# A change to a kernel

A Trainium2 kernel in raw Bass. Each change is traced through the code before it is run; then its result is given, and at the end why.

## The inputs

From the reference program:

~~~python
kernel_name = 'mk_flamingo_gated_d1_seqx_r2_133ca2'
~~~

The reference program's inputs, by name, type and shape:

~~~text
x: float32 [16, 512, 512]
ctx_1024: float32 [16, 512, 512]
mask_SxS2_bk0: bool [512, 512]
g_xattn: float32 [1]
g_ffn: float32 [1]
L0_xattn_Wq: float32 [512, 16, 32]
L0_xattn_Wk: float32 [512, 4, 32]
L0_xattn_Wv: float32 [512, 4, 32]
L0_xattn_Wo: float32 [128, 512]
L0_ffn_gate_w: float32 [512, 8]
L0_ffn_gate_b: float32 [8]
L0_ffn_w1: float32 [8, 512, 2048]
L0_ffn_b1: float32 [8, 2048]
L0_ffn_w2: float32 [8, 2048, 512]
L0_ffn_b2: float32 [8, 512]
~~~

## The kernel

This version passes the check below. Parts that the changes do not touch are left out, as marked.

~~~python
from contextlib import ExitStack
import numpy as np
import concourse.bass as bass
from concourse import mybir
ALU = mybir.AluOpType
ACT = mybir.ActivationFunctionType
AX = mybir.AxisListType
F32 = mybir.dt.float32
F32R = mybir.dt.float32r
I32 = mybir.dt.int32
U32 = mybir.dt.uint32
U8 = mybir.dt.uint8
P = 128
BATCHES, S, D = 16, 512, 512
TOKENS = BATCHES * S
NT = S // P
ND = D // P
QH, KVH, HD = 16, 4, 32
G = QH // KVH
PARTS = P // HD
UNITS = NT * KVH
E, TOP_K, FF = 8, 2, 2048
NF = FF // P
CAP = int(1.25 * TOKENS / E)
CT = CAP // P
ROWS = TOKENS + CAP
EPS = 1e-5
SCALE = float(HD) ** -0.5
MASKED = -3.0e38
FAR = 65536.0
def since(eng, sem, count, passed=None):
    if isinstance(count, int):
        if count > 0:
            eng.wait_ge(sem, count)
    else:
        eng.wait_ge(sem, count)
        if passed is not None:
            eng.sem_inc(passed, 1)
def product(nc, out, w_hi, w_lo, x_hi, x_lo, start, stop):
    nc.tensor.matmul(out, w_lo, x_hi, start=start, stop=False)
    nc.tensor.matmul(out, w_hi, x_lo, start=False, stop=False)
    return nc.tensor.matmul(out, w_hi, x_hi, start=False, stop=stop)
def attention_phase(nc, a):
    with ExitStack() as ctx:
        def sb(name, shape, dt=F32):
            return ctx.enter_context(nc.sbuf_tensor(name, shape, dt))
        def ps(name, shape):
            return ctx.enter_context(nc.psum_tensor(name, shape, F32))
        def sem(name):
            return ctx.enter_context(nc.semaphore(name))
# ... lines 51 to 57 left out
        unused = sb("unused", [P, E * CT, 2], I32)
# ... lines 59 to 86 left out
        row_sum = sb("row_sum", [P, UNITS])
        pT_sb = sb("pT_sb", [P, 2, S])
        inv_sum = sb("inv_sum", [P, KVH])
# ... lines 90 to 105 left out
        before = sb("before", [P, E])
        prior = sb("prior", [P, NT, E])
# ... lines 108 to 115 left out
        slot_i = sb("slot_i", [P, TOP_K, NT], I32)
        token_f = sb("token_f", [P, NT])
        info = sb("info", [P, TOP_K, NT, 2], I32)
        score_ps = ps("score_ps", [P, 2, S])
        pT_ps = ps("pT_ps", [P, 2, S])
        a_ps = ps("a_ps", [P, 2, S])
        y_ps = ps("y_ps", [P, S])
        o_bank = ps("o_bank", [P, S])
        o_ps, oT_ps, logit_ps = o_bank[:, 0:P], y_ps[:, 0:P], y_ps[:, 0:E]
        passed = sem("passed")
        kv_in = sem("kv_in")
        wq_in = sem("wq_in")
        rest_in = sem("rest_in")
        consts_set = sem("consts_set")
        tanh_set = sem("tanh_set")
        prepared = sem("prepared")
        prep_step = sem("prep_step")
        slots_cleared = sem("slots_cleared")
        padded = sem("padded")
        x_in = sem("x_in")
        ctx_in = sem("ctx_in")
        k_out = sem("k_out")
        q_out = sem("q_out")
        k_stacked = sem("k_stacked")
# ... lines 140 to 142 left out
        xn2_out = [sem(f"xn2_out{i}") for i in range(2)]
        routed = sem("routed")
        stats_set = sem("stats_set")
        aggr_set = sem("aggr_set")
# ... lines 147 to 153 left out
        exped = sem("exped")
        turned = sem("turned")
        pT_even = sem("pT_even")
        pT_odd = sem("pT_odd")
        weighed = sem("weighed")
        inv_set = sem("inv_set")
        o_set = sem("o_set")
# ... lines 161 to 173 left out
        gate_step = sem("gate_step")
# ... lines 175 to 179 left out
        A_STEPS = [("c", 0), ("c", 1), ("c", 2), ("c", 3), ("k", 0), ("v", 0),
                   ("x", 0), ("x", 1), ("x", 2), ("x", 3), ("q", 0)]
        NA = len(A_STEPS)
        LO_AT = {j: n for n, j in enumerate(j for j, (what, _) in enumerate(A_STEPS) if what != "v")}
        NLO = len(LO_AT)
        J_K, J_V, J_Q = 4, 5, 10
        LOADS = 6
        NCONST = 13
        PREPARE_AT = {J_K: "kv", J_Q - 3: "q", NA: "rest"}
        GD, GP = 11, 5
        RING = [("A", 0), ("A", 1), ("X", 1), ("A", 2), ("A", 3), ("A", 4), ("A", 5), ("X", 2), ("A", 6),
                ("A", 7), ("A", 8), ("A", 9), ("X", 3), ("A", 10), ("X", 0), ("R", 0)]
        assert len(RING) % 2 == 0
        def ring_bank(user):
            return a_ps[:, RING.index(user) % 2]
        def ring_free(eng, user, b):
            r = RING.index(user)
            while True:
                r -= 2
                what, k = RING[r % len(RING)]
# ... lines 200 to 212 left out
        k_parked, q_parked = (nc.dram_tensor(n, [2, P, S], F32, kind="Internal").ap() for n in ("k_parts", "q_parts"))
# ... lines 214 to 218 left out
        def bodies(emit, eng):
            emit(-1, 1, False, False, True)
            emit(0, 0, True, False, True)
            with eng.Fori(0, (BATCHES - 4) // 2) as i:
                emit(i * 2 + 1, 1, True, True, True)
                emit(i * 2 + 2, 0, True, True, True)
            emit(BATCHES - 3, 1, True, True, True)
            emit(BATCHES - 2, 0, True, True, True)
            emit(BATCHES - 1, 1, True, True, False)
            emit(BATCHES, 0, False, True, False)
        def due(slot, b, par, main, prev, n, first, every=1):
            for at, bb, pp, live in ((slot, b, par, main), (slot + UNITS, b - 1, 1 - par, prev)):
                k, rest = divmod(at - first, every)
                if live and rest == 0 and 0 <= k < n:
                    return k, bb, pp
            return None
        block = ctx.enter_context(nc.Block())
        @block.sync
        def _(sp):
# ... lines 238 to 246 left out
                     (g_raw[:, 0:1], a["g_xattn"].partition_broadcast(P)),
                     (g_raw[:, 1:2], a["g_ffn"].partition_broadcast(P))]
            assert len(loads) == LOADS
            for to, of in loads:
                sp.dma_start(to, of).then_inc(rest_in, 16)
            sp.wait_ge(consts_set, NCONST)
            sp.dma_start(a["slot_table"].rearrange("(n p) c -> p n c", p=P), unused[:]).then_inc(slots_cleared, 16)
            def emit(b, par, main, prev, nxt):
                n = b + 1
                for s in range(UNITS):
                    if isinstance(b, int) and b == 0 and s < (ROWS - TOKENS) // P:
                        sp.dma_start(out_t[TOKENS // P + s], zeros[:]).then_inc(padded, 16)
                        sp.dma_start(tab_t[TOKENS // P + s], zeros[:]).then_inc(padded, 16)
                    if s == 5 and nxt and not (isinstance(n, int) and n == BATCHES - 1):
                        since(sp, a_made, n * NA + 4, passed)
                        sp.dma_start(ctx_sb[:], c_v[n + 1]).then_inc(ctx_in, 16)
                    if s == 6 and nxt and not (isinstance(n, int) and n == BATCHES - 1):
                        since(sp, xn_set, n * NT + NT, passed)
                        sp.dma_start(x_sb[:], x_v[n + 1]).then_inc(x_in, 16)
                    if s == J_K + 1 and nxt:
                        park(n, k_parked, k_flat, J_K, k_out, k_stacked)
                    if s == J_K + 2 and nxt:
                        stack(n, k_stack[1 - par], k_parked, (0, 1, 0, 1), k_out, k_stacked)
                    if s == J_Q + 1 and nxt:
                        park(n, q_parked, q_flat, J_Q, q_out, q_stacked)
                    if s == J_Q + 2 and nxt:
                        stack(n, q_stack[1 - par], q_parked, (0, 0, 1, 1), q_out, q_stacked)
                    if it := due(s, b, par, main, prev, NT, 5, 4):
                        q, bb, _ = it
                        since(sp, x2_set, bb * NT + q - 1, passed)
                        sp.dma_start(x_again[:, q % 2], x_t[bb * NT + q]).then_inc(again_in[q % 2], 16)
                    if it := due(s, b, par, main, prev, NT, 11, 4):
                        q, bb, _ = it
                        since(sp, x2_set, bb * NT + q + 1, passed)
                        sp.dma_start(out_t[bb * NT + q], x2[:, q % 2]).then_inc(x2_out[q % 2], 16)
                    if it := due(s, b, par, main, prev, NT, 13, 4):
                        q, bb, _ = it
                        since(sp, xn2_set, bb * NT + q + 1, passed)
                        sp.dma_start(tab_t[bb * NT + q], xn2[:, q % 2]).then_inc(xn2_out[q % 2], 16)
            def park(n, to, of, j, out, stacked):
                since(sp, stacked, n * (PARTS * 16), passed)
                since(sp, a_hi, n * NA + j + 1, passed)
                since(sp, a_lo, n * NLO + LO_AT[j] + 1, passed)
                for part in range(2):
                    sp.dma_start(to[part], of[part][:].bitcast(F32)).then_inc(out, 16)
            def stack(n, to, of, parts, out, stacked):
                since(sp, out, (n + 1) * 32, passed)
                for g, part in enumerate(parts):
                    sp.dma_start(to[g * HD:(g + 1) * HD].bitcast(F32),
                                 of[part].rearrange("(h p) s -> p h s", p=HD)).then_inc(stacked, 16)
            bodies(emit, sp)
            sp.wait_ge(padded, 16 * 2 * ((ROWS - TOKENS) // P))
            for i in range(2):
                sp.wait_ge(x2_out[i], 16 * BATCHES * NT // 2)
                sp.wait_ge(xn2_out[i], 16 * BATCHES * NT // 2)
        @block.gpsimd
        def _(pool):
            nc.gpsimd.memset(ident[:], 0.0).then_inc(consts_set, 1)
            pool.wait_ge(consts_set, 1)
            nc.gpsimd.affine_select(out=ident[:], in_=ident[:], compare_op=ALU.not_equal, fill=1.0, base=0,
                                    pattern=[[-1, P]], channel_multiplier=1).then_inc(consts_set, 1)
            nc.gpsimd.memset(minus_half[:], -0.5).then_inc(consts_set, 1)
            nc.gpsimd.memset(unused[:], 0).then_inc(consts_set, 1)
            nc.gpsimd.memset(upto[:], 1.0).then_inc(consts_set, 1)
            nc.gpsimd.memset(zeros[:], 0.0).then_inc(consts_set, 1)
            nc.gpsimd.memset(ones[:], 1.0).then_inc(consts_set, 1)
            nc.gpsimd.memset(before[:], 0.0).then_inc(consts_set, 1)
            nc.gpsimd.iota(expert_no[:], [[1, E]], base=0, channel_multiplier=0,
                           allow_small_or_imprecise_dtypes=True).then_inc(consts_set, 1)
            nc.gpsimd.iota(slot_base[:], [[CAP, E]], base=-1, channel_multiplier=0,
                           allow_small_or_imprecise_dtypes=True).then_inc(consts_set, 1)
            nc.gpsimd.iota(token_f[:], [[P, NT]], base=0, channel_multiplier=1,
                           allow_small_or_imprecise_dtypes=True).then_inc(consts_set, 1)
            pool.wait_ge(consts_set, 11)
            nc.gpsimd.affine_select(out=upto[:], in_=upto[:], compare_op=ALU.is_ge, fill=0.0, base=0,
                                    pattern=[[1, P]], channel_multiplier=-1).then_inc(consts_set, 1)
            nc.gpsimd.iota(unused[:, :, 0].rearrange("p (e t) -> p e t", e=E), [[0, E], [P, CT]], base=TOKENS,
                           channel_multiplier=1).then_inc(consts_set, 1)
            def layernorm_scale(r, sh, mean, var, half, chain, done):
                nc.gpsimd.tensor_scalar(r, var, EPS, None, ALU.add).then_inc(chain, 1)
                nc.gpsimd.tensor_scalar(sh, mean, -1.0, None, ALU.mult).then_inc(chain, 1)
                since(pool, chain, done + 2, passed)
                nc.gpsimd.tensor_tensor(r, r, half, ALU.pow).then_inc(chain, 1)
                since(pool, chain, done + 3, passed)
                nc.gpsimd.tensor_tensor(sh, sh, r, ALU.mult).then_inc(chain, 1)
                since(pool, chain, done + 4, passed)
            def emit(b, par, main, prev, nxt):
                n = b + 1
                for s in range(UNITS):
# ... lines 336 to 355 left out
                    if it := due(s, b, par, main, prev, 1, 28):
# ... lines 357 to 363 left out
                        for t in range(NT):
                            nc.gpsimd.tensor_tensor(prior[:, t + 1] if t < NT - 1 else before[:], prior[:, t],
                                                    either[:, t], ALU.add)\
                                .then_inc(before_step, 1)
                            since(pool, before_step, bb * NT + t + 1, passed)
                    if it := due(s, b, par, main, prev, 1, 30):
                        _, bb, _ = it
                        since(pool, gate_step, (bb + 1) * GD + 6, passed)
                        for k in range(TOP_K):
                            nc.gpsimd.tensor_copy(info[:, k, :, 0], token_f[:]).then_inc(info_step, 1)
                        nc.gpsimd.tensor_scalar(info[:, 0, :, 1].bitcast(F32), share[:], g_tanh[:, 1:2], None,
                                                ALU.mult).then_inc(info_step, 1)
                        nc.gpsimd.tensor_tensor(ratio[:], ratio[:], share[:], ALU.mult).then_inc(gate_pool, 1)
                        since(pool, gate_pool, bb * GP + 4, passed)
                        nc.gpsimd.tensor_scalar(info[:, 1, :, 1].bitcast(F32), ratio[:], g_tanh[:, 1:2], None,
                                                ALU.mult).then_inc(info_step, 1)
                        since(pool, info_step, bb * 4 + 4, passed)
                        nc.gpsimd.tensor_scalar(token_f[:], token_f[:], float(S), None, ALU.add).then_inc(gate_pool, 1)
                    if it := due(s, b, par, main, prev, 1, 31):
                        _, bb, _ = it
                        since(pool, gate_step, (bb + 1) * GD + GD, passed)
                        if isinstance(bb, int) and bb == 0:
                            pool.wait_ge(slots_cleared, 16)
                        for k in range(TOP_K):
                            for t in range(NT):
                                nc.gpsimd.indirect_dma_start(
                                    out=a["slot_table"], out_offset=bass.IndirectOffsetOnAxis(
                                        ap=slot_i[:, k, t:t + 1], axis=0),
                                    in_=info[:, k, t, :], in_offset=None,
                                    bounds_check=E * CAP - 1, oob_is_err=False).then_inc(routed, 16)
                        since(pool, routed, (bb + 1) * (TOP_K * NT * 16), passed)
            bodies(emit, pool)
        @block.scalar
        def _(act):
            def emit(b, par, main, prev, nxt):
                n = b + 1
                for s in range(UNITS):
                    if it := due(s, b, par, main, prev, UNITS, 1):
                        u, bb, _ = it
                        act.wait_ge(masked, bb * UNITS + u + 1)
                        nc.scalar.activation(probs[:, u % 4], probs[:, u % 4], ACT.Exp, bias=row_min[:, u % 4],
                                             scale=-1.0, accum_out=row_sum[:, u:u + 1]).then_inc(exped, 1)
                    if isinstance(b, int) and b < 0 and s == NA:
                        act.wait_ge(rest_in, 16 * LOADS)
                        nc.scalar.activation(g_tanh[:], g_raw[:], ACT.Tanh).then_inc(tanh_set, 1)
                    if nxt and s < NA:
                        what, k = A_STEPS[s]
                        bank = ring_bank(("A", s))
                        act.wait_ge(a_made, n * NA + s + 1)
                        if what in "cx":
                            since(act, a_made, (n - 1) * NA + (J_V if what == "c" else J_Q) + 1)
                            to = (cT if what == "c" else xT)[0][:, k]
                        elif what == "v":
                            to = v_sb[1 - par][:].rearrange("p t e -> p (t e)")
                        else:
                            since(act, k_out if what == "k" else q_out, n * 32)
                            to = (k_flat if what == "k" else q_flat)[0][:]
                        nc.scalar.activation(to, bank, ACT.Copy).then_inc(a_hi, 1)
                    if it := due(s, b, par, main, prev, NT, 8, 4):
                        q, bb, _ = it
                        act.wait_ge(oT_made, bb * NT + q + 1)
                        since(act, y_made, bb * NT + q)
                        nc.scalar.activation(oT_hi[:], oT_ps, ACT.Copy).then_inc(oT_hi_set, 1)
                    if it := due(s, b, par, main, prev, NT, 13, 4):
                        q, bb, pp = it
                        act.wait_ge(xn2T_made, bb * NT + q + 1)
                        since(act, logits_made, bb * NT + q)
                        nc.scalar.activation(xn2T[:].rearrange("p c t -> p (c t)"), ring_bank(("X", q)), ACT.Copy)\
                            .then_inc(xn2T_set, 1)
                    if (it := due(s, b, par, main, prev, UNITS, 2)) and it[0] % 2 == 1:
                        u, bb, _ = it
                        act.wait_ge(turned, bb * UNITS + u + 1)
                        since(act, weighed, bb * UNITS + u - 1)
                        nc.scalar.activation(pT_sb[:, 1], pT_ps[:, 1], ACT.Copy).then_inc(pT_odd, 1)
                    if it := due(s, b, par, main, prev, 1, 29):
                        _, bb, _ = it
                        act.wait_ge(gate_pool, bb * GP + 3)
                        nc.scalar.activation(ratio[:], gap[:], ACT.Exp).then_inc(ratio_set, 1)
            bodies(emit, act)
        @block.vector
        def _(dve):
            prep = [0]
            def then(ins):
                prep[0] += 1
                ins.then_inc(prep_step, 1)
                dve.wait_ge(prep_step, prep[0])
            def split(*parts):
                for raw, hi, lo in parts:
                    last = nc.vector.tensor_copy(hi[:], raw[:])
                then(last)
                for raw, hi, lo in parts:
                    last = nc.vector.tensor_tensor(lo[:], raw[:], hi[:].bitcast(F32), ALU.subtract)
                return last
            def prepare(step):
# ... lines 458 to 468 left out
                else:
                    dve.wait_ge(tanh_set, 1)
                    dve.wait_ge(rest_in, 16 * LOADS)
                    then(nc.vector.tensor_scalar(wo_raw[:], wo_raw[:], g_tanh[:, 0:1], None, ALU.mult))
                    split((wo_raw, wo_hi, wo_lo)).then_inc(gate_step, GD)
                    nc.vector.tensor_scalar(mask_bias[:], mask_u8[:], 1.0, -MASKED, ALU.subtract, ALU.mult)\
                        .then_inc(prepared, 1)
                    dve.wait_ge(prepared, 3)
                    dve.wait_ge(consts_set, NCONST)
            def emit(b, par, main, prev, nxt):
                n = b + 1
                for s in range(UNITS):
                    if it := due(s, b, par, main, prev, NT, 7, 4):
                        q, bb, _ = it
                        m = bb * NT + q
                        dve.wait_ge(weighed, bb * UNITS + 4 * q + 4)
                        since(dve, oT_made, m)
                        nc.vector.reciprocal(inv_sum[:], row_sum[:, 4 * q:4 * q + 4]).then_inc(inv_set, 1)
                        dve.wait_ge(inv_set, m + 1)
                        nc.vector.tensor_tensor(
                            o_sb[:].rearrange("p (h e) -> p h e", h=KVH),
                            o_ps.rearrange("p (h e) -> p h e", h=KVH),
                            inv_sum[:].unsqueeze(2).to_broadcast([P, KVH, HD]), ALU.mult).then_inc(o_set, 1)
                    if it := due(s, b, par, main, prev, NT, 10, 4):
                        q, bb, _ = it
                        m = bb * NT + q
# ... lines 495 to 498 left out
                        nc.vector.tensor_tensor(x2[:, q % 2], y_ps[:], x_again[:, q % 2], ALU.add).then_inc(x2_set, 1)
                    if isinstance(b, int) and b < 0 and s in PREPARE_AT:
                        prepare(PREPARE_AT[s])
                    if main:
# ... lines 503 to 507 left out
                    if nxt and s in LO_AT:
                        what, k = A_STEPS[s]
                        hi, lo = {"c": cT, "x": xT, "k": k_flat, "q": q_flat}[what]
                        if what in "cx":
                            hi, lo = hi[:, k], lo[:, k]
                        else:
                            hi, lo = hi[:], lo[:]
                        dve.wait_ge(a_hi, n * NA + s + 1)
                        nc.vector.tensor_tensor(lo, ring_bank(("A", s)), hi.bitcast(F32), ALU.subtract)\
                            .then_inc(a_lo, 1)
                    if it := due(s, b, par, main, prev, NT, 8, 4):
                        q, bb, _ = it
                        dve.wait_ge(oT_hi_set, bb * NT + q + 1)
                        nc.vector.tensor_tensor(oT_lo[:], oT_ps, oT_hi[:].bitcast(F32), ALU.subtract)\
                            .then_inc(oT_lo_set, 1)
                    if nxt and 1 <= s <= NT:
                        since(dve, stats_set, n * NT + s, passed)
                        since(dve, ln_step, n * 4, passed)
                        nc.vector.bn_aggr(mean_var[:, s - 1], stats[:, s - 1]).then_inc(aggr_set, 1)
                    if it := due(s, b, par, main, prev, NT, 10, 4):
                        q, bb, _ = it
                        dve.wait_ge(x2_set, bb * NT + q + 1)
                        nc.vector.bn_stats(stats2[:], x2[:, q % 2]).then_inc(stats2_set, 1)
                    if (it := due(s, b, par, main, prev, UNITS, 2)) and it[0] % 2 == 0:
                        u, bb, _ = it
                        dve.wait_ge(turned, bb * UNITS + u + 1)
                        since(dve, weighed, bb * UNITS + u - 1)
                        nc.vector.tensor_copy(pT_sb[:, 0], pT_ps[:, 0]).then_inc(pT_even, 1)
                    if it := due(s, b, par, main, prev, NT, 15, 4):
                        q, bb, _ = it
                        dve.wait_ge(logits_made, bb * NT + q + 1)
                        nc.vector.tensor_tensor(logits[:, q], logit_ps, gate_b[:], ALU.add).then_inc(logits_set, 1)
                    if it := due(s, b, par, main, prev, NT, 10, 4):
                        q, bb, _ = it
                        m = bb * NT + q
# ... lines 543 to 548 left out
                    if it := due(s, b, par, main, prev, 1, 27):
# ... lines 550 to 559 left out
                        dve.wait_ge(gate_step, g + 2)
                        nc.vector.tensor_copy(best_f[:], best_no[:, :, 0:TOP_K]).then_inc(gate_step, 1)
                        dve.wait_ge(gate_step, g + 3)
                        for k in range(TOP_K):
# ... lines 564 to 567 left out
                    if it := due(s, b, par, main, prev, 1, 30):
                        _, bb, _ = it
                        g = (bb + 1) * GD
                        dve.wait_ge(ratio_set, bb + 1)
                        nc.vector.tensor_scalar(denom[:], ratio[:], 1.0, None, ALU.add).then_inc(gate_step, 1)
                        dve.wait_ge(gate_step, g + 5)
                        nc.vector.reciprocal(share[:], denom[:]).then_inc(gate_step, 1)
                    if it := due(s, b, par, main, prev, 1, 31):
                        _, bb, _ = it
# ... lines 577 to 585 left out
                        dve.wait_ge(gate_step, g + 8)
                        for k in range(TOP_K):
                            last = nc.vector.tensor_tensor(picked[:, k], chosen[:, k], slot_e[:], ALU.mult)
                        last.then_inc(gate_step, 1)
                        dve.wait_ge(gate_step, g + 9)
                        nc.vector.tensor_reduce(slot_f[:], picked[:], AX.X, ALU.add).then_inc(gate_step, 1)
                        dve.wait_ge(gate_step, g + 10)
                        nc.vector.tensor_copy(slot_i[:], slot_f[:]).then_inc(gate_step, 1)
            bodies(emit, dve)
        @block.tensor
        def _(pe):
            pe.wait_ge(consts_set, 2)
            def turn(to, of):
                return nc.tensor.transpose(to, of, ident[:])
            def prepare(n, par, j):
                what, k = A_STEPS[j]
# ... lines 602 to 611 left out
                else:
                    through = 4 if what in "kv" else 10
                    pe.wait_ge(a_hi, n * NA + through)
                    pe.wait_ge(a_lo, n * NLO + sum(i < through for i in LO_AT))
                    w_hi, w_lo = w_split[what]
# ... lines 617 to 628 left out
            def emit(b, par, main, prev, nxt):
                n = b + 1
                for s in range(UNITS):
                    if isinstance(b, int) and b < 0 and s < NA and A_STEPS[s][0] in "kq":
                        pe.wait_ge(prepared, 1 if A_STEPS[s][0] == "k" else 2)
                    if isinstance(b, int) and b == 0 and s == 0:
                        pe.wait_ge(prepared, 3)
                        pe.wait_ge(consts_set, NCONST)
                    if main:
                        q, h = divmod(s, KVH)
# ... lines 639 to 642 left out
                        nc.tensor.matmul(score_ps[:, s % 2], q_stack[par][:, h, q * P:(q + 1) * P], k_stack[par][:, h],
                                         start=True, stop=True).then_inc(scored, 1)
                    if nxt and s < NA:
                        prepare(n, 1 - par, s)
                    if it := due(s, b, par, main, prev, UNITS, 2):
                        u, bb, _ = it
                        pe.wait_ge(exped, bb * UNITS + u + 1)
                        since(pe, pT_odd if u % 2 else pT_even, bb * (UNITS // 2) + u // 2)
                        for t in range(NT):
                            last = turn(pT_ps[:, u % 2, t * P:(t + 1) * P], probs[:, u % 4, t * P:(t + 1) * P])
                        last.then_inc(turned, 1)
                    if it := due(s, b, par, main, prev, NT, 8, 4):
                        q, bb, _ = it
                        m = bb * NT + q
                        pe.wait_ge(o_set, m + 1)
                        since(pe, x2_set, m)
                        since(pe, logits_set, m - 1)
                        turn(oT_ps, o_sb[:]).then_inc(oT_made, 1)
                    if it := due(s, b, par, main, prev, NT, 9, 4):
                        q, bb, _ = it
                        m = bb * NT + q
                        pe.wait_ge(oT_hi_set, m + 1)
                        pe.wait_ge(oT_lo_set, m + 1)
                        product(nc, y_ps[:], oT_hi[:], oT_lo[:], wo_hi[:], wo_lo[:], True, True).then_inc(y_made, 1)
                    if it := due(s, b, par, main, prev, NT, 13, 4):
                        q, bb, pp = it
# ... lines 669 to 674 left out
                    if it := due(s, b, par, main, prev, NT, 15, 4):
# ... lines 676 to 678 left out
                        y_count = bb * NT + q + 2
                        pe.wait_ge(x2_set, min(y_count, BATCHES * NT) if isinstance(y_count, int) else y_count)
                        for c in range(ND):
                            last = nc.tensor.matmul(logit_ps, xn2T[:, c], gate_w[:, c],
# ... lines 683 to 692 left out
                    if it := due(s, b, par, main, prev, UNITS, 3):
                        u, bb, pp = it
                        q, h = divmod(u, KVH)
                        pe.wait_ge(pT_odd if u % 2 else pT_even, bb * (UNITS // 2) + u // 2 + 1)
                        if u == 0:
                            pe.wait_ge(a_hi, bb * NA + J_V + 1)
                        if h == 0:
                            since(pe, o_set, bb * NT + q)
# ... lines 701 to 706 left out
def expert_phase(nc, a):
    with ExitStack() as ctx:
        def sb(name, shape, dt=F32):
            return ctx.enter_context(nc.sbuf_tensor(name, shape, dt))
        def ps(name, shape):
            return ctx.enter_context(nc.psum_tensor(name, shape, F32))
        def sem(name):
            return ctx.enter_context(nc.semaphore(name))
        BLOCKS = [(0, 4), (4, 7), (7, 10)]
        NB = len(BLOCKS)
        STEPS = NB * NF
        WIDE = max(t1 - t0 for t0, t1 in BLOCKS)
# ... lines 719 to 722 left out
        x_rows = sb("x_rows", [P, 2, D])
# ... lines 724 to 728 left out
        y_sb = sb("y_sb", [P, WIDE, D])
# ... lines 730 to 732 left out
        take = sb("take", [P, CT, 2], I32)
# ... lines 734 to 736 left out
        t_ps = ps("t_ps", [P, 2, D])
        passed = sem("passed2")
# ... lines 739 to 742 left out
        b2_in = sem("b2_in")
        take_in = sem("take_in")
        give_in = sem("give_in")
        staged_in = [sem(f"staged_in{i}") for i in range(2)]
        w_hi_set = sem("w_hi_set")
        w_lo_set = sem("w_lo_set")
        gathered = [sem(f"gathered{i}") for i in range(2)]
        x_turned = sem("x_turned")
        xT_hi_set = sem("xT2_hi_set")
        xT_lo_set = sem("xT2_lo_set")
        h_made = sem("h_made")
        h_set = sem("h_set")
        h_lo_set = sem("h_lo_set")
        stepped = sem("stepped")
# ... lines 757 to 763 left out
        def block_of(t):
            return next(i for i, (t0, t1) in enumerate(BLOCKS) if t0 <= t < t1)
        TURNS = {4: (0, 7), 7: (0, 8), 10: (0, 9), 19: (1, 0), 22: (1, 1), 25: (1, 2), 28: (1, 3),
                 35: (1, 4), 38: (1, 5), 41: (1, 6)}
        EARLY = BLOCKS[0][1]
        AHEAD = 3
        def turn_at(g, e, first, last):
            if first and 1 <= g < 4:
                return e, EARLY + g - 1
            if g in TURNS:
                later, t = TURNS[g]
                if not (later and last):
                    return e + later, t
            return None
        def refills_at(g, e, first, last):
            if first and g + AHEAD < NF:
                return e, g + AHEAD
            if not first and g < 2:
                return e, NF - 2 + g
            if not last and g >= STEPS - NF + 2:
                return e + 1, g - (STEPS - NF + 2)
            return None
        def experts(emit, eng):
            emit(0, True, False)
            with eng.Fori(1, E - 1) as e:
                emit(e, False, False)
            emit(E - 1, False, True)
        def uses(i, e, blk):
            return e * sum(i < t1 - t0 for t0, t1 in BLOCKS) + sum(i < t1 - t0 for t0, t1 in BLOCKS[:blk])
        block = ctx.enter_context(nc.Block())
        @block.sync
        def _(sp):
            def stage(e, f):
                since(sp, w_lo_set, e * NF + f - 1, passed)
                sp.dma_start(staged[:, f % 2, 0:D].rearrange("p (c m) -> p c m", c=ND), w1_v[e, f])\
                    .then_inc(staged_in[f % 2], 16)
                sp.dma_start(staged[:, f % 2, D:2 * D], w2_v[e, f]).then_inc(staged_in[f % 2], 16)
            sp.dma_start(take[:], slots_v[0]).then_inc(take_in, 16)
            stage(0, 0)
            stage(0, 1)
            sp.dma_start(b1_rows[:], a["b1"].rearrange("e (f m) -> (e f) m", m=P)).then_inc(b1_in, 16)
            stage(0, 2)
            def emit(e, first, last):
                for g in range(STEPS):
                    if g == 3:
                        for i in range(WIDE):
                            since(sp, added[i], uses(i, e, 0) * 16, passed)
                        sp.dma_start(give[:], slots_v[e]).then_inc(give_in, 16)
                        since(sp, y_set, e * CT, passed)
                        sp.dma_start(b2[:], a["b2"][e].partition_broadcast(P)).then_inc(b2_in, 16)
                    if g == 6 and not last:
                        for i in range(2):
                            since(sp, gathered[i], (e + 1) * (CT // 2 * 16), passed)
                        sp.dma_start(take[:], slots_v[e + 1]).then_inc(take_in, 16)
                    if of := refills_at(g, e, first, last):
                        stage(*of)
            experts(emit, sp)
            for i in range(WIDE):
                sp.wait_ge(added[i], uses(i, E, 0) * 16)
        @block.gpsimd
        def _(pool):
            nc.gpsimd.memset(ident[:], 0.0).then_inc(ident_set, 1)
            pool.wait_ge(ident_set, 1)
            nc.gpsimd.affine_select(out=ident[:], in_=ident[:], compare_op=ALU.not_equal, fill=1.0, base=0,
                                    pattern=[[-1, P]], channel_multiplier=1).then_inc(ident_set, 1)
            def gather(e, t):
                since(pool, take_in, (e + 1) * 16, passed)
                since(pool, x_turned, e * CT + t - 1, passed)
                nc.gpsimd.indirect_dma_start(
                    out=x_rows[:, t % 2], out_offset=None, in_=a["xn2_table"],
                    in_offset=bass.IndirectOffsetOnAxis(ap=take[:, t, 0:1], axis=0)).then_inc(gathered[t % 2], 16)
            for t in range(EARLY + 2):
                gather(0, t)
            def emit(e, first, last):
                for g in range(STEPS):
                    if of := turn_at(g, e, first, last):
                        ee, t = of
                        if t + 2 < CT:
                            gather(ee, t + 2)
                        elif not last:
                            gather(ee + 1, t + 2 - CT)
                    if g % NF == 2 and (g > 2 or not first):
                        scatter_block(*((e, g // NF - 1) if g > 2 else (e - 1, NB - 1)))
            def scatter_block(e, blk):
                t0, t1 = BLOCKS[blk]
                since(pool, give_in, (e + 1) * 16, passed)
                if blk == 0:
                    for i in range(WIDE):
                        since(pool, added[i], uses(i, e, 0) * 16, passed)
                for i in range(t1 - t0):
                    since(pool, y_weighed, e * CT + t0 + i + 1, passed)
                    nc.gpsimd.indirect_dma_start(
                        out=a["out"], out_offset=bass.IndirectOffsetOnAxis(ap=give[:, t0 + i, 0:1], axis=0),
                        in_=y_sb[:, i], in_offset=None, compute_op=ALU.add).then_inc(added[i], 16)
            experts(emit, pool)
            scatter_block(E - 1, NB - 1)
        @block.scalar
        def _(act):
            act.wait_ge(b1_turned, 1)
            nc.scalar.activation(b1T[:], t_ps[:, 1, 0:P], ACT.Copy).then_inc(b1_set, 1)
            def x_high(e, t):
                act.wait_ge(x_turned, e * CT + t + 1)
                since(act, h_made, (e - 1) * STEPS + NF * (block_of(t) + 1))
                nc.scalar.activation(xT_hi[:, t].rearrange("p c t -> p (c t)"), t_ps[:, t % 2], ACT.Copy)\
                    .then_inc(xT_hi_set, 1)
            def w_high(e, f):
                act.wait_ge(staged_in[f % 2], (e * (NF // 2) + f // 2 + 1) * 32)
                since(act, stepped, (e - 1) * STEPS + (NB - 1) * NF + f + 1)
                nc.scalar.activation(w_hi[:, f], staged[:, f % 2], ACT.Copy).then_inc(w_hi_set, 1)
            def weigh_block(e, blk):
                t0, t1 = BLOCKS[blk]
                act.wait_ge(give_in, (e + 1) * 16)
                for i in range(t1 - t0):
                    act.wait_ge(y_set, e * CT + t0 + i + 1)
                    nc.scalar.activation(y_sb[:, i], y_sb[:, i], ACT.Copy,
                                         scale=give[:, t0 + i, 1:2].bitcast(F32)).then_inc(y_weighed, 1)
            for t in range(4):
                x_high(0, t)
            for f in range(AHEAD):
                w_high(0, f)
            def emit(e, first, last):
                for g in range(STEPS):
                    blk, f = divmod(g, NF)
                    n = (BLOCKS[blk][1] - BLOCKS[blk][0]) * P
                    since(act, h_made, e * STEPS + g + 1, passed)
                    since(act, stepped, e * STEPS + g - 1, passed)
                    bias = b1T[:, bass.ds(e * NF + f, 1)]
                    nc.scalar.activation(h[:, g % 2, 0:n], h_ps[:, g % 2, 0:n], ACT.Relu, bias=bias)
                    nc.scalar.activation(h_hi[:, g % 2, 0:n], h_ps[:, g % 2, 0:n], ACT.Relu, bias=bias)\
                        .then_inc(h_set, 1)
                    if of := turn_at(g, e, first, last):
                        x_high(*of)
                    if of := refills_at(g, e, first, last):
                        w_high(*of)
                    if f == 1 and (g > 1 or not first):
                        weigh_block(*((e, blk - 1) if blk else (e - 1, NB - 1)))
            experts(emit, act)
            weigh_block(E - 1, NB - 1)
        @block.vector
        def _(dve):
            def x_low(e, t):
                dve.wait_ge(xT_hi_set, e * CT + t + 1)
                nc.vector.tensor_tensor(xT_lo[:, t].rearrange("p c t -> p (c t)"), t_ps[:, t % 2],
                                        xT_hi[:, t].rearrange("p c t -> p (c t)").bitcast(F32), ALU.subtract)\
                    .then_inc(xT_lo_set, 1)
            def w_low(e, f):
                dve.wait_ge(w_hi_set, e * NF + f + 1)
                nc.vector.tensor_tensor(w_lo[:, f], staged[:, f % 2], w_hi[:, f].bitcast(F32), ALU.subtract)\
                    .then_inc(w_lo_set, 1)
            def bias_block(e, blk):
                t0, t1 = BLOCKS[blk]
                dve.wait_ge(b2_in, (e + 1) * 16)
                for i in range(t1 - t0):
                    if t0 + i < t1 - 1:
                        dve.wait_ge(y_made, e * (CT - NB) + t0 - blk + i + 1)
                    else:
                        dve.wait_ge(stepped, e * STEPS + (blk + 1) * NF)
                    since(dve, added[i], uses(i, e, blk) * 16)
                    nc.vector.tensor_tensor(y_sb[:, i], y_ps[:, i], b2[:], ALU.add).then_inc(y_set, 1)
            for t in range(4):
                x_low(0, t)
            for f in range(AHEAD):
                w_low(0, f)
            def emit(e, first, last):
                for g in range(STEPS):
                    blk, f = divmod(g, NF)
                    n = (BLOCKS[blk][1] - BLOCKS[blk][0]) * P
                    dve.wait_ge(h_set, e * STEPS + g + 1)
                    nc.vector.tensor_tensor(h_lo[:, g % 2, 0:n], h[:, g % 2, 0:n], h_hi[:, g % 2, 0:n].bitcast(F32),
                                            ALU.subtract).then_inc(h_lo_set, 1)
                    if of := turn_at(g, e, first, last):
                        x_low(*of)
                    if of := refills_at(g, e, first, last):
                        w_low(*of)
                    if f == 0 and (g > 0 or not first):
                        bias_block(*((e, blk - 1) if blk else (e - 1, NB - 1)))
            experts(emit, dve)
            bias_block(E - 1, NB - 1)
        @block.tensor
        def _(pe):
            pe.wait_ge(ident_set, 2)
            pe.wait_ge(b1_in, 16)
            nc.tensor.transpose(t_ps[:, 1, 0:P], b1_rows[:], ident[:]).then_inc(b1_turned, 1)
            pe.wait_ge(b1_set, 1)
            def turn(e, t):
                pe.wait_ge(gathered[t % 2], (e * (CT // 2) + t // 2 + 1) * 16)
                since(pe, xT_lo_set, e * CT + t - 1)
                for c in range(ND):
                    last = nc.tensor.transpose(t_ps[:, t % 2, c * P:(c + 1) * P], x_rows[:, t % 2, c * P:(c + 1) * P],
                                               ident[:])
                last.then_inc(x_turned, 1)
            def first_product(e, g):
                blk, f = divmod(g, NF)
                t0, t1 = BLOCKS[blk]
                if blk == 0:
                    pe.wait_ge(w_lo_set, e * NF + f + 1)
                if f == 0:
                    pe.wait_ge(xT_lo_set, e * CT + t1)
                since(pe, h_set, e * STEPS + g - 1)
                for c in range(ND):
                    w = slice(c * P, (c + 1) * P)
                    last = product(nc, h_ps[:, g % 2, 0:(t1 - t0) * P], w_hi[:, f, w], w_lo[:, f, w],
                                   xT_hi[:, t0:t1, c], xT_lo[:, t0:t1, c], c == 0, c == ND - 1)
                last.then_inc(h_made, 1)
            def second_product(e, g):
                blk, f = divmod(g, NF)
                t0, t1 = BLOCKS[blk]
                pe.wait_ge(h_lo_set, e * STEPS + g + 1)
                for i in range(t1 - t0):
                    if f == 0:
                        b0, b1 = BLOCKS[blk - 1]
                        since(pe, y_set, (e if blk else e - 1) * CT + min(b0 + i + 1, b1))
                    t = slice(i * P, (i + 1) * P)
                    last = product(nc, y_ps[:, i], h_hi[:, g % 2, t], h_lo[:, g % 2, t],
                                   w_hi[:, f, D:2 * D], w_lo[:, f, D:2 * D], f == 0, f == NF - 1)
                    if f == NF - 1 and i < t1 - t0 - 1:
                        last.then_inc(y_made, 1)
                last.then_inc(stepped, 1)
            for t in range(EARLY):
                turn(0, t)
            def emit(e, first, last):
                for g in range(STEPS):
                    first_product(e, g)
                    if of := turn_at(g, e, first, last):
                        turn(*of)
                    if g > 0:
                        second_product(e, g - 1)
                    elif not first:
                        second_product(e - 1, STEPS - 1)
            experts(emit, pe)
            second_product(E - 1, STEPS - 1)
TABLE_KIND = "Internal"
def build(nc, a):
    attention_phase(nc, a)
    expert_phase(nc, a)
_INS = {"x": "x", "ctx": "ctx_1024", "mask": "mask_SxS2_bk0", "g_xattn": "g_xattn", "g_ffn": "g_ffn",
# ... lines 1000 to 1002 left out
def kernel(**inputs):
# ... lines 1004 to 1007 left out
    for name, of in _INS.items():
        v = np.ascontiguousarray(inputs[of])
        arrays[f"in_{name}"] = v
        a[name] = nc.dram_tensor(f"in_{name}", v.shape, mybir.dt.from_np(v.dtype), kind="ExternalInput").ap()
    a["out"] = nc.dram_tensor("out_rows", [ROWS, D], F32, kind="ExternalOutput").ap()
    a["xn2_table"] = nc.dram_tensor("xn2_table", [ROWS, D], F32, kind=TABLE_KIND).ap()
    a["slot_table"] = nc.dram_tensor("slot_table", [E * CAP, 2], I32, kind=TABLE_KIND).ap()
# ... lines 1015 to 1018 left out
~~~

## The check

Each version is built for the chip and then run in the instruction-level simulator with its race detector on. The run must end, and the outputs must be finite and agree with the reference within bounds. A version can fail by a data race, a semaphore race, a deadlock, NaN or inf, wrong values, a read of memory that it has not written, or a refusal by the build. The simulator fills memory that was never written with NaN and refuses most reads of bytes that still belong to an earlier tile. The race detector takes semaphore waits and drains, with what follows from them, as order. Queue order serves between TensorE's matmuls and transposes, except in the row-tile case below; on another engine it does not order a compute instruction's write after an earlier compute instruction's read, whatever the distance. It also counts as data races, when nothing orders them, two engines on one PSUM bank and 32-partition quadrant, reads included; two matmuls from different row tiles of one tiling mode into one bank and quadrant; and two Pool instructions in which different Q7 cores both read or both write the same 16 partitions, the cores being counted from each operand's start partition. A wait on an engine's compute instruction covers its earlier compute instructions. Most reads of SBUF or PSUM bytes last written under another tensor's name are refused, padding included.

## Change 1, to the kernel above

~~~diff
--- before.py
+++ after.py
@@ -185,7 +185,7 @@
         J_K, J_V, J_Q = 4, 5, 10
         LOADS = 6
         NCONST = 13
-        PREPARE_AT = {J_K: "kv", J_Q - 3: "q", NA: "rest"}
+        PREPARE_AT = {1: "kv", J_K: "q", NA: "rest"}
         GD, GP = 11, 5
         RING = [("A", 0), ("A", 1), ("X", 1), ("A", 2), ("A", 3), ("A", 4), ("A", 5), ("X", 2), ("A", 6),
                 ("A", 7), ("A", 8), ("A", 9), ("X", 3), ("A", 10), ("X", 0), ("R", 0)]
@@ -369,6 +369,7 @@
                     if it := due(s, b, par, main, prev, 1, 30):
                         _, bb, _ = it
                         since(pool, gate_step, (bb + 1) * GD + 6, passed)
+                        since(pool, routed, bb * (TOP_K * NT * 16), passed)
                         for k in range(TOP_K):
                             nc.gpsimd.tensor_copy(info[:, k, :, 0], token_f[:]).then_inc(info_step, 1)
                         nc.gpsimd.tensor_scalar(info[:, 0, :, 1].bitcast(F32), share[:], g_tanh[:, 1:2], None,
@@ -391,8 +392,8 @@
                                         ap=slot_i[:, k, t:t + 1], axis=0),
                                     in_=info[:, k, t, :], in_offset=None,
                                     bounds_check=E * CAP - 1, oob_is_err=False).then_inc(routed, 16)
-                        since(pool, routed, (bb + 1) * (TOP_K * NT * 16), passed)
             bodies(emit, pool)
+            pool.wait_ge(routed, BATCHES * (TOP_K * NT * 16))
         @block.scalar
         def _(act):
             def emit(b, par, main, prev, nxt):
@@ -430,11 +431,11 @@
                         since(act, logits_made, bb * NT + q)
                         nc.scalar.activation(xn2T[:].rearrange("p c t -> p (c t)"), ring_bank(("X", q)), ACT.Copy)\
                             .then_inc(xn2T_set, 1)
-                    if (it := due(s, b, par, main, prev, UNITS, 2)) and it[0] % 2 == 1:
+                    if (it := due(s, b, par, main, prev, UNITS, 2)) and it[0] % 2 == 0:
                         u, bb, _ = it
                         act.wait_ge(turned, bb * UNITS + u + 1)
                         since(act, weighed, bb * UNITS + u - 1)
-                        nc.scalar.activation(pT_sb[:, 1], pT_ps[:, 1], ACT.Copy).then_inc(pT_odd, 1)
+                        nc.scalar.activation(pT_sb[:, 0], pT_ps[:, 0], ACT.Copy).then_inc(pT_even, 1)
                     if it := due(s, b, par, main, prev, 1, 29):
                         _, bb, _ = it
                         act.wait_ge(gate_pool, bb * GP + 3)
@@ -482,9 +483,8 @@
                         q, bb, _ = it
                         m = bb * NT + q
                         dve.wait_ge(weighed, bb * UNITS + 4 * q + 4)
+                        dve.wait_ge(inv_set, m + 1)
                         since(dve, oT_made, m)
-                        nc.vector.reciprocal(inv_sum[:], row_sum[:, 4 * q:4 * q + 4]).then_inc(inv_set, 1)
-                        dve.wait_ge(inv_set, m + 1)
                         nc.vector.tensor_tensor(
                             o_sb[:].rearrange("p (h e) -> p h e", h=KVH),
                             o_ps.rearrange("p (h e) -> p h e", h=KVH),
@@ -520,6 +520,11 @@
                         dve.wait_ge(oT_hi_set, bb * NT + q + 1)
                         nc.vector.tensor_tensor(oT_lo[:], oT_ps, oT_hi[:].bitcast(F32), ALU.subtract)\
                             .then_inc(oT_lo_set, 1)
+                    if it := due(s, b, par, main, prev, NT, 6, 4):
+                        q, bb, _ = it
+                        dve.wait_ge(exped, bb * UNITS + 4 * q + 4)
+                        since(dve, o_set, bb * NT + q)
+                        nc.vector.reciprocal(inv_sum[:], row_sum[:, 4 * q:4 * q + 4]).then_inc(inv_set, 1)
                     if nxt and 1 <= s <= NT:
                         since(dve, stats_set, n * NT + s, passed)
                         since(dve, ln_step, n * 4, passed)
@@ -528,11 +533,11 @@
                         q, bb, _ = it
                         dve.wait_ge(x2_set, bb * NT + q + 1)
                         nc.vector.bn_stats(stats2[:], x2[:, q % 2]).then_inc(stats2_set, 1)
-                    if (it := due(s, b, par, main, prev, UNITS, 2)) and it[0] % 2 == 0:
+                    if (it := due(s, b, par, main, prev, UNITS, 2)) and it[0] % 2 == 1:
                         u, bb, _ = it
                         dve.wait_ge(turned, bb * UNITS + u + 1)
                         since(dve, weighed, bb * UNITS + u - 1)
-                        nc.vector.tensor_copy(pT_sb[:, 0], pT_ps[:, 0]).then_inc(pT_even, 1)
+                        nc.vector.tensor_copy(pT_sb[:, 1], pT_ps[:, 1]).then_inc(pT_odd, 1)
                     if it := due(s, b, par, main, prev, NT, 15, 4):
                         q, bb, _ = it
                         dve.wait_ge(logits_made, bb * NT + q + 1)
@@ -747,6 +752,7 @@
         w_hi_set = sem("w_hi_set")
         w_lo_set = sem("w_lo_set")
         gathered = [sem(f"gathered{i}") for i in range(2)]
+        first_in = sem("first_in")
         x_turned = sem("x_turned")
         xT_hi_set = sem("xT2_hi_set")
         xT_lo_set = sem("xT2_lo_set")
@@ -788,6 +794,8 @@
             with eng.Fori(1, E - 1) as e:
                 emit(e, False, False)
             emit(E - 1, False, True)
+        def gathers_to(e, t):
+            return e * (CT // 2) + t // 2 + 1 - EARLY // 2
         def uses(i, e, blk):
             return e * sum(i < t1 - t0 for t0, t1 in BLOCKS) + sum(i < t1 - t0 for t0, t1 in BLOCKS[:blk])
         block = ctx.enter_context(nc.Block())
@@ -813,7 +821,7 @@
                         sp.dma_start(b2[:], a["b2"][e].partition_broadcast(P)).then_inc(b2_in, 16)
                     if g == 6 and not last:
                         for i in range(2):
-                            since(sp, gathered[i], (e + 1) * (CT // 2 * 16), passed)
+                            since(sp, gathered[i], gathers_to(e, CT - 2 + i) * 16, passed)
                         sp.dma_start(take[:], slots_v[e + 1]).then_inc(take_in, 16)
                     if of := refills_at(g, e, first, last):
                         stage(*of)
@@ -832,7 +840,12 @@
                 nc.gpsimd.indirect_dma_start(
                     out=x_rows[:, t % 2], out_offset=None, in_=a["xn2_table"],
                     in_offset=bass.IndirectOffsetOnAxis(ap=take[:, t, 0:1], axis=0)).then_inc(gathered[t % 2], 16)
-            for t in range(EARLY + 2):
+            pool.wait_ge(take_in, 16)
+            for t in range(EARLY):
+                nc.gpsimd.indirect_dma_start(
+                    out=y_sb[:, t], out_offset=None, in_=a["xn2_table"],
+                    in_offset=bass.IndirectOffsetOnAxis(ap=take[:, t, 0:1], axis=0)).then_inc(first_in, 16)
+            for t in range(EARLY, EARLY + 2):
                 gather(0, t)
             def emit(e, first, last):
                 for g in range(STEPS):
@@ -945,11 +958,15 @@
             pe.wait_ge(b1_in, 16)
             nc.tensor.transpose(t_ps[:, 1, 0:P], b1_rows[:], ident[:]).then_inc(b1_turned, 1)
             pe.wait_ge(b1_set, 1)
-            def turn(e, t):
-                pe.wait_ge(gathered[t % 2], (e * (CT // 2) + t // 2 + 1) * 16)
+            def turn(e, t, early=False):
+                if early:
+                    pe.wait_ge(first_in, EARLY * 16)
+                else:
+                    pe.wait_ge(gathered[t % 2], gathers_to(e, t) * 16)
                 since(pe, xT_lo_set, e * CT + t - 1)
                 for c in range(ND):
-                    last = nc.tensor.transpose(t_ps[:, t % 2, c * P:(c + 1) * P], x_rows[:, t % 2, c * P:(c + 1) * P],
+                    last = nc.tensor.transpose(t_ps[:, t % 2, c * P:(c + 1) * P],
+                                               (y_sb[:, t] if early else x_rows[:, t % 2])[:, c * P:(c + 1) * P],
                                                ident[:])
                 last.then_inc(x_turned, 1)
             def first_product(e, g):
@@ -980,7 +997,7 @@
                         last.then_inc(y_made, 1)
                 last.then_inc(stepped, 1)
             for t in range(EARLY):
-                turn(0, t)
+                turn(0, t, early=True)
             def emit(e, first, last):
                 for g in range(STEPS):
                     first_product(e, g)
~~~

### Trace

1. The diff, hunk by hunk.
 - `PREPARE_AT`: weight preparation on VectorE moves from s=4 and s=7 to s=1 and s=4 of the b=-1 body.
 - Pool slot 30: a new wait on `routed` for bb*128. Slot 31 loses its wait for (bb+1)*128, and a final wait for 16*128 follows the bodies.
 - `pT_sb[:,0]`/`pT_ps[:,0]`/`pT_even` go to ScalarE, and index 1/`pT_odd` to VectorE.
 - The `inv_sum` reciprocal moves from slot 7 to slot 6 and waits on `exped` and `o_set`.
 - Expert phase: new semaphore `first_in`, and `gathers_to`, which lowers the `gathered` targets by 2 per parity.
 - Tiles 0..3 of expert 0 are gathered into `y_sb[:, t]` and turned from there.

2. `PREPARE_AT`. TensorE waits `prepared` >= 1 at s=4 and >= 2 at s=10, and the rest step needs 3. The order kv, q, rest is kept, so the counts mean the same. "rest" stays at s=11, where ScalarE issues `tanh_set`. Does the earlier kv step block something it needs? The weight loads come from the sync queue, and the printed part of that queue has only a `consts_set` wait ahead of its bodies. The inner lines of `prepare` are left out, so nothing is claimed about them. The printed waits form no cycle.

3. ScalarE even copy. At u=0 it waits `turned` bb*16+1 and `weighed` bb*16-1, meaning that units up to 14 of the earlier batch are weighed. That covers the last reader of `pT_sb[:,0]`. At u=2 it waits `weighed` bb*16+1, so unit 0 is done. TensorE refills `pT_ps[:,0]` only after `pT_even` reaches bb*8+u//2, and the weighing waits for bb*8+u//2+1. These counts go by parity and not by engine, so they still match. Each half of `pT_ps` is 512 fp32, which is one bank, so the two engines read different banks.

4. Orders that rested on which engine did the copying.
 - `v_sb[1-par]` is written by ScalarE at s=5 of body n-1. Its last reader is unit 15 of batch n-2, weighed at s=2 of that body. ScalarE at s=4 (u=2) has waited `weighed` (n-1)*16+1, which covers it.
 - `probs[:, u%4]` is reused by unit u+4. VectorE now waits `turned` directly for odd u at slot u+2. For even u it waits for unit u+1 at slot u+3, which covers u. Both precede slot u+4.
 - `oT_hi` and `xn2T` have their own waits on `y_made` and `logits_made`.

5. Could the swap form a cycle? ScalarE at slot 4q+8 waits `oT_made` before the copy of u=4q+6. TensorE issues that unit's transposes and then the oT turn in the same slot. They need `exped` for 4q+6 (slot 4q+7), `pT_even` for u=4q+4 (slot 4q+6), and `o_set` from VectorE slot 4q+7. That VectorE step needs unit 4q+3 weighed at TensorE slot 4q+6, which needs `pT_odd` from VectorE slot 4q+5. Every dependence listed points to an earlier slot, or to an earlier step of the same slot.

6. The reciprocal. At q=0 slot 6 waits `exped` bb*16+4, so `row_sum` columns 0..3 are written. For q=3 it is slot 18, which is s=2 of the next body, with `exped` bb*16+16. Rewriting `row_sum` column 12 needs the next batch's `masked` at s=12, a later VectorE increment that covers the read. `inv_sum` is overwritten after `o_set` = m, and m multiplications are then finished. The slot 7 multiplication waits `inv_set` m+1, already issued at slot 6. `weighed` bb*16+4q+4 still guards `o_ps`. The pair is ordered both ways.

7. Routing, `info`. For bb=0 the count is 0. In the loop, slot 30 of bb=1 waits 128, all eight scatters of batch 0, before the four writes of `info`. The scatters of bb=1 are issued after it at slot 31, so two batches never share `routed` in flight and `slot_table` writes of different batches are ordered. The last eight are covered by 2048 after the bodies.

8. Routing, `slot_i`. The scatters read it as their offset, and VectorE rewrites it at slot 31 of the next batch. Does anything order that write after the reads now? The printed waits there are on `gate_step`, which VectorE raises itself. The nearest Pool link printed is `ratio_set`, from `gate_pool` bb*GP+3, which comes before Pool's slot 30. So the old order came through Pool's blocking wait, while the new `routed` wait at slot 30 has no printed path to VectorE before its `slot_i` copy. Two things may still close it. The `gate_pool` increments come later on Pool than the earlier scatter instructions, and the Trainium skill's page on DMA says that GpSimd's own cores compute the descriptors. If the offsets count as read by that instruction, the later Pool increment covers them. Also, the slot 31 lines before `g + 8` are left out and may carry a wait. The printed lines show neither a completed-DMA wait nor its absence. This remains the weakest place.

9. Other buffers the removed wait touched: `token_f` is read and written on Pool with `info_step` bb*4+4 waited first. `share` and `ratio` are not read by the scatters. They do not depend on `routed`.

10. Expert counts. CAP=1280, CT=10, EARLY=4. `gathers_to(0,4)`=1, (0,5)=1, (0,8)=3, (0,9)=3, (1,0)=4, (7,9)=38. Parity 0 receives tiles 4, 6, 8 in expert 0, which is 3, and then five per expert. The sync wait before refilling `take` is e*5+3 per parity, which is exactly the gathers of tiles 8 and 9. The `since` in `gather` for tile 4 asks `x_turned` 3 and for tile 5 asks 4. TensorE supplies both from the `first_in` tiles alone, so no cycle arises.

11. `take` against the four new gathers: refilling waits `gathered`. Those gathers were issued after `x_turned` >= 3, and TensorE produced that after `first_in` = 64, the full 16 for each of four DMAs. The Trainium skill's page on DMA says only the full count means all data landed, and here the total of all four is awaited. The chain closes.

12. `y_sb` as a landing area: four slots (WIDE=4) for t=0..3, each [P,512] fp32 like `x_rows`, so the DMA and TensorE operands are legal SBUF views. The bytes are written under the name `y_sb` before the transposes. VectorE's first write, `bias_block(0,0)`, waits `y_made` or `stepped`, both raised by TensorE after those transposes. The scatters from `y_sb` come after `y_weighed`. `x_rows` halves start with tiles 4 and 5, written before `turn` reads them. One more semaphore is small against the 256 on the core, of which some are reserved.

13. Weighing. The swap, the reciprocal, the gather counts and the `y_sb` reuse all close. The riskiest new access is VectorE's write of `slot_i` in the batch after a scatter. It closes if the offset read belongs to the Pool instruction, which the `gate_pool` increment behind `dve.wait_ge(ratio_set, bb + 1)` then covers, or if an unseen line waits. Otherwise it is a data race. No printed line establishes a failure, so the forecast is a pass, with a data race on `slot_i` as the alternative.

Verdict before the run: it passes the check (chance of passing: 66 in 100).

### Result

The version failed with a data race.

~~~text
RaceCondition: Single-core race (core 0)
WRITE(slot_i) without proper synchronization with prior op READ(slot_i) that updates routed to 16, but this WRITE only waited on routed >= 0.
Prior Instruction I-845 :  PL DMACopy out=[dt.int32@slot_table_set:[[2, 10240], [1, 2]]] in=[dt.int32@info_set:[[16, 128], [1, 2]], dt.int32@slot_i_set:[[8, 128], [1, 1]], R[Pool_val_10239_843]] queue=qPoolDynamic mode=Copy oob_is_err=False cce_op=AluOpType.bypass single_packet=False ant_dge_precooked=False  update:S[routed]+=16
Current Instruction I-3366 : DVE TensorCopy wait:S[gate_step]>=R[DVE_tmp_2815] out=[dt.int32@slot_i_set:[[8, 128], [1, 8]]] in=[dt.float32@slot_f_set:[[8, 128], [1, 8]]]  update:S[gate_step]++1
~~~

## Trying a fix

Step 8 found it. `READ(slot_i)` is the offset read of Pool's scatter I-845, which brings `routed` to 16; `WRITE(slot_i)` is VectorE's I-3366, ordered only behind `routed >= 0`. VectorE needs its own wait for `bb * 128` before that copy, leaving Pool unblocked.

~~~diff
--- before.py
+++ after.py
@@ -595,4 +595,5 @@
                         dve.wait_ge(gate_step, g + 9)
                         nc.vector.tensor_reduce(slot_f[:], picked[:], AX.X, ALU.add).then_inc(gate_step, 1)
+                        since(dve, routed, bb * (TOP_K * NT * 16))
                         dve.wait_ge(gate_step, g + 10)
                         nc.vector.tensor_copy(slot_i[:], slot_f[:]).then_inc(gate_step, 1)
~~~

The wait for `bb * 128` covers all eight scatters of every earlier batch before `slot_i` changes. Later increments of `routed` follow Pool's slot 30 wait for the same count, and also this write through `gate_step`, so the new wait should be race free. The awaited scatters were issued a body earlier, so no cycle forms. The remaining risk is a second fault of this large change that the first one hid, perhaps on a left-out line. Chance of passing: 84 in 100.

The patched version passed the check.

The pass confirms that VectorE's own wait on `routed` closes the race on `slot_i`; the patched version was not run on a chip. The patch cures the fault. VectorE, and what is queued behind that wait, can now be held until the earlier scatters land, while Pool keeps the later wait that the change gave it. One place remains open: on the printed lines the `slots_cleared` wait is not emitted for batch 0, though the run reported no race there.

## Why change 1 failed

A DMA's read of its offsets ends, for the check, with that DMA's own semaphore; the message itself shows this by tying the read to `routed`. The Trainium skill's DMA page names the completion semaphore as the ordering an author has.

Before the change, Pool's blocking wait after the scatters came ahead of the next batch's `gate_pool` increments, and VectorE inherited it through `ratio_set`. Harm on a chip is unclear, since the rewrite comes a batch later.

The trace in hindsight. Step 8 found the exact pair and the too-late wait, but it also held that if the offsets count as read by the scatter instruction, "the later Pool increment covers them". That is false for the check, and step 13 let the pair go on the same ground, "if the offset read belongs to the Pool instruction". The scatter's only increment is `.then_inc(routed, 16)`, so a later `gate_pool` increment from a compute instruction proves nothing about the reads of a DMA that Pool has not waited for. The removed wait, which step 8 itself credited with the old order, had no replacement on the path to VectorE.

Step 7 was also incomplete: it ordered scatters of different batches but not the clear before batch 0's. `isinstance(bb, int) and bb == 0` is tested only at slot 31, and `emit(0, 0, True, False, True)` has no previous batch, so batch 0's slot 31 falls in the `Fori` body, where `bb` is not a Python int. On the printed lines the `slots_cleared` wait is not emitted, in the starting kernel too. The patched version leaves this as it was and passes; whether a left-out line orders the clear cannot be seen.

To carry over. When a blocking wait on a DMA's semaphore is removed or moved later, list every operand the DMA reads, its offsets included, and every one it writes. Check that each engine that rewrites one of them, or reads one that the DMA writes, is still ordered behind that DMA; reaching that semaphore's full count through some chain of waits is the sure way.
